# A change to a kernel

A Trainium2 kernel in raw Bass. Each change is traced through the code before it is run; then its result is given, and at the end why.

## The inputs

From the reference program:

~~~python
kernel_name = 'mk_adaln_d2_jaxref_r4_8c1d48'
~~~

The reference program's inputs, by name, type and shape:

~~~text
L0_attn_x: float32 [8, 512, 256]
L0_attn_wq: float32 [256, 256]
L0_attn_wk: float32 [256, 256]
L0_attn_wv: float32 [256, 256]
L0_attn_wproj: float32 [256, 256]
L0_attn_g_rms: float32 [16]
L0_ffn_w1_w: float32 [1024, 256]
L0_ffn_w1_s: float32 [1024]
L0_ffn_w2_w: float32 [1024, 256]
L0_ffn_w2_s: float32 [1024]
L0_ffn_h1_w: float32 [1024, 1024]
L0_ffn_h1_s: float32 [1024]
L0_ffn_h2_w: float32 [1024, 1024]
L0_ffn_h2_s: float32 [1024]
L0_ffn_w3_w: float32 [256, 1024]
L0_ffn_w3_s: float32 [256]
L0_c: float32 [8, 256]
L0_wmod: float32 [256, 1536]
L1_attn_Wq: float32 [16, 256, 16]
L1_attn_bq: float32 [16, 16]
L1_attn_Wk: float32 [16, 256, 16]
L1_attn_bk: float32 [16, 16]
L1_attn_Wv: float32 [16, 256, 16]
L1_attn_bv: float32 [16, 16]
L1_attn_Wo: float32 [16, 16, 256]
L1_attn_bo: float32 [16, 256]
L1_attn_gate: float32 [16]
L1_ffn_ln_g: float32 [256]
L1_ffn_ln_b: float32 [256]
L1_ffn_attn_w: float32 [256, 256]
L1_ffn_attn_b: float32 [256]
L1_ffn_gate_w: float32 [256, 8]
L1_ffn_w1: float32 [8, 256, 1024]
L1_ffn_b1: float32 [8, 1024]
L1_ffn_w2: float32 [8, 1024, 256]
L1_ffn_b2: float32 [8, 256]
L1_ffn_next_w: float32 [256, 256]
L1_ffn_next_b: float32 [256]
L1_c: float32 [8, 256]
L1_wmod: float32 [256, 1536]
~~~

## The kernel

This version passes the check below. Parts that the changes do not touch are left out, as marked.

~~~python
import math
from contextlib import ExitStack
import concourse.bass as bass
import numpy as np
# ... lines 5 to 10 stand in the diff
B, T, C, H, HD = 8, 512, 256, 16, 16
TT = T // 128
FT = C // 128
# ... lines 14 to 20 left out
FW = (2 * FT + 2 * 8 + 2) * 1024 // 32
# ... lines 22 to 25 left out
class Batch:
    def __init__(self, table, b, i=None, par=None):
# ... lines 28 to 38 left out
        self.order = {n: k for k, n in enumerate(self.slot.values())}
# ... lines 40 to 43 left out
        full, last = len(every), n_of(True, True, False)
        if static and b <= 0:
            self.base = before0 * (b + 1)
        elif static and b == B:
            self.base = before1 + full * (B - 2) + last
# ... lines 49 to 68 left out
    def sem(name):
        taken.append(nc.alloc_semaphore(name=prefix + name))
        return taken[-1]
# ... lines 72 to 75 left out
def by_token(tile):
    return tile[:, :, :].rearrange("p f t -> p (f t)").rearrange("p (t c) -> p t c", t=TT)
# ... lines 78 to 99 left out
MLP_AT = dict(X=230, W=246, TA0=244, TA1=245, STAT=247, GUESS=249, XN=251, TB0=256, TB1=258)
# ... lines 101 to 112 left out
def attention(nc, layer, d, keep, ahead=None):
# ... lines 114 to 132 left out
    with ExitStack() as ctx:
        pre = f"A{layer}_"
        sb = lambda n, s, t=F32: ctx.enter_context(nc.sbuf_tensor(pre + n, s, t))
        pb = lambda n, s, t=F32: ctx.enter_context(nc.psum_tensor(pre + n, s, t))
        sem = phase_semaphores(nc, ctx, pre)
        mod = keep["mod"]
        xt = sb("xt", [128, TT, C]) if L0 else by_token(keep["rare"])
        st6, mv, fence = sb("st6", [128, TT, 6]), sb("mv", [128, TT, 2]), sb("fence", [128, 1])
# ... lines 141 to 147 left out
        X = pb("X", [128, T])
# ... lines 149 to 203 left out
        def sync_steps(sp):
# ... lines 205 to 227 left out
            def store_part(i):
                sp.wait_ge(f_low, i + 1)
                sp.dma_start(d["w_hi"][i, :, :], f_hi[:, i % 2, :]).then_inc(f_st[i % 2], 16)
                sp.dma_start(d["w_lo"][i, :, :], f_lo[:, i % 2, :]).then_inc(f_st[i % 2], 16)
# ... lines 232 to 253 left out
            def step(p):
# ... lines 255 to 271 left out
                if L0 and p == 0:
                    for n in range(2):
                        sp.dma_start(xT[n][:, :, :], d["x_feat"][n, :, :].rearrange("(f p) t -> p f t", p=128)).then_inc(xT_ld[n], 16)
# ... lines 275 to 306 left out
                if b is not None:
                    sp.wait_ge(*out("P1" if L0 else "YT1", b))
                    sp.dma_start(d["x_out"][b, :, :].rearrange("(f p) t -> p f t", p=128),
                                 (xT[b % 2] if L0 else yT)[:, :, :]).then_inc(x_st[b % 2], 16)
# ... lines 311 to 324 left out
        def gpsimd_steps(pool):
# ... lines 326 to 342 left out
            def weight_part(i):
# ... lines 344 to 350 left out
                nc.gpsimd.tensor_tensor(f_lo[:, i % 2, :], src, hi, ALU.subtract).then_inc(f_low, 1)
            def root_of(v, guess_, work, out, chain, done):
# ... lines 353 to 356 left out
                nc.gpsimd.tensor_scalar(work, work, -0.5, 1.5, ALU.mult, ALU.add).then_inc(chain, 1)
# ... lines 358 to 402 left out
            def step(p):
# ... lines 404 to 406 left out
                for f in range(FT):
                    n = at(p, "HL", f)
                    if n is not None:
                        pool.wait_ge(h_high, FT * n + f + 1)
                        nc.gpsimd.tensor_tensor(tile("hl", n)[:, f, :], tile("hf", n)[:, f, :], tile("hh", n)[:, f, :], ALU.subtract).then_inc(h_low, 1)
# ... lines 412 to 418 left out
                if L0:
# ... lines 420 to 423 left out
                    for h in range(2):
                        n = at(p, "VAR", h)
                        if n:
                            pool.wait_ge(q_sum, TT * n + 2 * h + 2)
                            nc.gpsimd.tensor_scalar(rv[:, :], rv[:, :], 1.0 / HD, EPS, ALU.mult, ALU.add).then_inc(q_var, 1)
# ... lines 429 to 437 left out
                    for f in range(FT):
                        b = at(p, f"YT{f}", late=2)
                        if b is not None:
# ... lines 441 to 443 left out
                            nc.gpsimd.tensor_tensor(yTl[:, f, :], yT[:, f, :], yTh[:, f, :], ALU.subtract).then_inc(yT_low, 1)
                    if p in STAGE_AT:
                        weight_part(STAGE_AT.index(p))
                else:
                    for i in range(4):
                        n = at(p, f"QK{i}", late=2)
                        if n is not None:
# ... lines 451 to 454 left out
                            nc.gpsimd.tensor_tensor(tr[2 * (i // 2) + 1][:, i % 2, :], tile("qkf", n)[:, i % 2, :],
                                                    tr[2 * (i // 2)][:, i % 2, :], ALU.subtract).then_inc(qk_low, 1)
            def finish():
                if L0:
                    pool.wait_ge(f_flag, 1)
                    nc.gpsimd.partition_all_reduce(f_red[:, 1:2], f_red[:, 0:1], 128, bass.bass_isa.ReduceOp.max).then_inc(f_all, 1)
                    pool.wait_ge(f_all, 1)
                    nc.gpsimd.tensor_copy(keep["flag"][:, :], f_red[:, 1:2]).then_inc(f_int, 1)
                    pool.wait_ge(f_int, 1)
# ... lines 464 to 615 left out
        def vector_steps(dve):
            gb = lambda a: a.unsqueeze(1).to_broadcast([128, TT, a.shape[-1]])
            hd2 = HD // 2
            def split_weights():
                if not L0:
                    dve.wait_ge(b_high, 1)
                    nc.vector.scalar_tensor_tensor(out=bl[:, :], in0=bf[:, :], scalar=WS, in1=b2[0:1, :],
                                                   op0=ALU.mult, op1=ALU.subtract).then_inc(b_low, 1)
                dve.wait_ge(w_high, 1)
                nc.vector.scalar_tensor_tensor(out=wl[:, :, :], in0=w_st[:, :, :], scalar=WS, in1=wh[:, :, :],
                                               op0=ALU.mult, op1=ALU.subtract).then_inc(w_split, 1)
# ... lines 627 to 632 left out
            def split_projection():
                dve.wait_ge(w_high, 2)
                nc.vector.scalar_tensor_tensor(out=wp_l[:, :, :], in0=wp_st[:, :, :], scalar=WS, in1=wp_h[:, :, :],
                                               op0=ALU.mult, op1=ALU.subtract).then_inc(w_split, 1)
            def root_first(h):
# ... lines 638 to 644 left out
                nc.vector.scalar_tensor_tensor(out=rr[:, :], in0=work, scalar=1.5, in1=rln[:, 1, :],
                                               op0=ALU.add, op1=ALU.mult).then_inc(q_newton_v, 1)
                dve.wait_ge(q_newton_v, NEWTON * h + 3)
            def rotate_first(tt):
# ... lines 649 to 667 left out
                nc.vector.tensor_tensor(qo[:, tt % 2, :], ro_v[:, 0, :], ro_v[:, 1, :], ALU.add).then_inc(q_rot_v, 1)
            def modulation(i):
# ... lines 670 to 675 left out
                for a in (1, 4):
                    if m0 <= 2 * a < m1:
                        scale = mod[:, l, :, 2 * a:2 * a + 2]
                        nc.vector.tensor_scalar(scale, scale, 1.0, None, ALU.add).then_inc(gated, 1)
                        n += 1
                for a in (2, 5):
# ... lines 682 to 692 left out
                    nc.vector.scalar_tensor_tensor(out=gate, in0=sign, scalar=-1.0, in1=gate, op0=ALU.add, op1=ALU.mult
                                                   ).then_inc(gated, 1)
                    n += 4
            def maximum(n):
# ... lines 697 to 704 left out
                nc.vector.tensor_reduce(M[G % 2][:, tt, o:o + 1], SM[:, n % 2, :], AX, ALU.max, negate=True).then_inc(max_s, 1)
            def out_of_bank(name, n):
                if name[0] == "P":
# ... lines 708 to 710 left out
                    nc.vector.scalar_tensor_tensor(out=xT[n % 2][:, f, :], in0=X[:, :], scalar=mod[:, layer, n, 4 + f:5 + f],
                                                   in1=xT[n % 2][:, f, :], op0=ALU.mult, op1=ALU.add).then_inc(out(name, n)[0], 1)
                elif name[0] == "H":
# ... lines 714 to 717 left out
                    elif n >= 1:
                        dve.wait_ge(lo_st, 32 * n)
                    nc.vector.tensor_copy(features(n, i)[:, :, :], bank(name, n).bitcast(F16).rearrange("p (a t) -> p a t", a=2)).then_inc(out(name, n)[0], 1)
            def step(p):
# ... lines 722 to 737 left out
                if not L0 and G is not None:
                    dve.wait_ge(y_sq, G + 1)
                    nc.vector.tensor_reduce(keep["norm2"][:, G, :], ysq[:, :].rearrange("p (t d) -> p t d", d=HD), AX, ALU.add
# ... lines 741 to 747 left out
                if n is not None:
# ... lines 749 to 752 left out
                    for tt in range(TT):
                        nc.vector.bn_aggr(mv[:, tt, :], st6[:, tt, :]).then_inc(agg, 1)
                if L0:
                    for tt in range(TT):
                        n = at(p, "SUM", tt)
                        if n is not None:
# ... lines 759 to 762 left out
                            k = 2 * H * (tt % 2)
                            nc.vector.tensor_reduce(rv[:, k:k + 2 * H], sq[:, tt % 2, :].rearrange("p (h d) -> p h d", d=HD),
                                                    AX, ALU.add).then_inc(q_sum, 1)
# ... lines 766 to 772 stand in the diff
                name, n = jobs.get(p - 1, ("", 0))
                if name[0:1] == "P":
                    out_of_bank(name, n)
# ... lines 776 to 786 left out
                if L0:
                    for h in range(2):
                        if at(p, "VAR", h) == 0:
                            dve.wait_ge(q_sum, 2 * h + 2)
                            dve.wait_ge(const, 2)
                            nc.vector.scalar_tensor_tensor(out=rv[:, :], in0=rv[:, :], scalar=1.0 / HD, in1=eps[:, :],
                                                           op0=ALU.mult, op1=ALU.add).then_inc(q_var, 1)
# ... lines 794 to 798 left out
            def finish():
                if L0:
                    dve.wait_ge(f_seen, 4 * B)
                    nc.vector.tensor_reduce(f_red[:, 0:1], f_max[:, :], AX, ALU.max).then_inc(f_rows, 1)
                    dve.wait_ge(f_rows, 1)
                    nc.vector.tensor_scalar(f_red[:, 0:1], f_red[:, 0:1], 0.0, None, ALU.is_gt).then_inc(f_flag, 1)
            return step, finish
        def tensor_steps(pe):
            id32, id16 = keep["id32"], keep["id16"]
            def product(out, todo, first, last):
                for n_, (a, c) in enumerate(todo):
                    ins = nc.tensor.matmul(out, a, c, start=first and n_ == 0, stop=last and n_ == len(todo) - 1)
                return ins
            def job(name, n):
# ... lines 813 to 815 left out
                elif L0 and (name, n) in shared:
# ... lines 817 to 838 left out
                elif name in ("T0", "T1"):
# ... lines 840 to 843 left out
                elif name[:2] == "QK" and L0:
                    hh, hl = tile("hh", n), tile("hl", n)
                    tt = int(name[2])
                    t_ = slice(tt * 128, tt * 128 + 128)
                    for f in range(FT):
                        pe.wait_ge(h_low, FT * n + f + 1)
                        ins = product(to, ((hh[:, f, t_], wh[:, f, 0:2 * C]), (hh[:, f, t_], wl[:, f, 0:2 * C]),
                                                (hl[:, f, t_], wh[:, f, 0:2 * C])), f == 0, f == FT - 1)
                elif name[:2] == "QK":
# ... lines 853 to 859 left out
                elif name[0] == "V":
                    hh, hl = tile("hh", n), tile("hl", n)
                    for h in range(2):
                        tt = 2 * int(name[1]) + h
                        t_ = slice(tt * 128, tt * 128 + 128)
# ... lines 865 to 975 left out
        xT = [sb("xT0", [128, FT, T]), keep["rare"]] if L0 else None
# ... lines 977 to 994 left out
        later.update(xn=xn_, hf=hf_, hh=hh_, hl=hl_, qkf=qkf_, tr=tr_)
        f_hi, f_lo = (sb("f_hi", [128, 2, FW], F16), sb("f_lo", [128, 2, FW], F16)) if L0 else (None, None)
        f_max, f_red = (sb("f_max", [128, 4 * B]), sb("f_red", [128, 2])) if L0 else (None, None)
# ... lines 998 to 1011 left out
        def _(sp):
# ... lines 1013 to 1016 left out
            for p in range(BEGIN, END):
                step(p)
                if L0 and p == MLP_AT["X"]:
# ... lines 1020 to 1026 left out
        def _(pool):
            start, step, finish = gpsimd_steps(pool)
# ... lines 1029 to 1036 left out
            finish()
# ... lines 1038 to 1056 left out
        def _(dve):
            step, finish = vector_steps(dve)
            if L0:
                statistics, normalise = ahead["vector"](dve)
            for p in range(BEGIN, END):
                step(p)
                if L0 and p == MLP_AT["STAT"]:
                    statistics(xt)
# ... lines 1065 to 1067 left out
            finish()
# ... lines 1069 to 1083 left out
HM = HID // 128
HS = 64.0
BLOCKS = 3 * HM + FT
def mlp0(nc, d, keep, stay):
    table = mlp_slots()
    with ExitStack() as ctx:
        sb = lambda n, s, t=F32: ctx.enter_context(nc.sbuf_tensor("B_" + n, s, t))
        pb = lambda n, s, t=F32: ctx.enter_context(nc.psum_tensor("B_" + n, s, t))
        sem = phase_semaphores(nc, ctx, "B_")
        xT, hh, hl = [stay("xT0", [128, FT, T])], [stay("hh0", [128, FT, T], F16)], [stay("hl0", [128, FT, T], F16)]
        NW = (2 * FT * HID + 2 * HM * HID + HM * C) // FW
        W0 = 6
        wh0 = stay("wh0", [128, W0 * FW], F16)
        sv, s3 = stay("sv", [128, 4, HM]), stay("s3", [128, FT])
# ... lines 1098 to 1103 stand in the diff
        x_ld = [sem(f"x_ld{k}") for k in range(2)]
        ot_st, row_st = keep["ot_st"], keep["row_st"]
        row_mm, row_s = sem("row_mm"), sem("row")
# ... lines 1107 to 1114 left out
        before = Batch(table, -1)
        def load_input(sp, k):
            sp.dma_start(xT[k.pn][:, :, :], d["x1"][one(k.b + 1), :, :].rearrange("o (f p) t -> p (o f) t", p=128)
                         ).then_inc(x_ld[k.pn], 16)
        def load_high(sp, part):
            c0, c1 = ((0, 6), (6, 18), (18, 30), (30, 32))[part]
            to = wh0[:, :] if part == 0 else wh[:, (c0 - W0) * FW:(c1 - W0) * FW]
            sp.dma_start(to.rearrange("p (c n) -> p c n", n=FW), d["w_hi"][c0:c1, :, :].rearrange("c p n -> p c n")
                         ).then_inc(wh_ld[part], 16)
        def low_half(pool, k, f, hf):
            pool.wait_ge(job_out, k.job(f"TB{f}n"))
            nc.gpsimd.tensor_tensor(hl[k.pn][:, f, :], hf[:, f, :], hh[k.pn][:, f, :], ALU.subtract).then_inc(h_low, 1)
# ... lines 1127 to 1143 left out
        def statistics(dve, k, xtok):
            n = k.b + 1
            dve.wait_ge(job_out, k.job("TA1n"))
            for tt in range(TT):
                nc.vector.bn_stats(st6[:, tt, :], xtok[:, tt, :]).then_inc(bns, 1)
            dve.wait_ge(bns, n * TT + TT)
            nc.vector.memset(fence[:, :], 0.0)
            for tt in range(TT):
                nc.vector.bn_aggr(mv[:, tt, :], st6[:, tt, :]).then_inc(agg, 1)
            dve.wait_ge(agg, n * TT + TT)
            nc.vector.tensor_scalar(ve[:, :], mv[:, :, 1], EPS, None, ALU.add).then_inc(ve_s, 1)
            nc.vector.tensor_copy(cur[:, :], keep["mod"][:, 0, one(n), :].rearrange("p o c -> p (o c)")).then_inc(cur_s, 1)
        def normalise(dve, k, xtok, xn):
# ... lines 1157 to 1163 left out
            nc.vector.scalar_tensor_tensor(out=rstd[:, :], in0=lnr[:, 2, :], scalar=1.5, in1=lnr[:, 1, :],
                                           op0=ALU.add, op1=ALU.mult).then_inc(newton, 1)
            dve.wait_ge(newton, (n + 1) * NEWTON)
            for tt in range(TT):
                nc.vector.tensor_scalar(xn[:, tt, :], xtok[:, tt, :], mv[:, tt, 0:1], rstd[:, tt:tt + 1],
                                        ALU.subtract, ALU.mult).then_inc(xn_s, 1)
# ... lines 1170 to 1187 left out
        def tensor_ahead(pe):
            def tokens(i, bank):
                if i == 0:
                    pe.wait_ge(x_ld[before.pn], 16)
                turn_tokens(xT[before.pn], i, bank)
# ... lines 1193 to 1201 left out
        xo = sb("xo", [128, FT, T])
# ... lines 1203 to 1213 left out
        PA, PD, X = pb("PA", [128, 4, T]), pb("PD", [128, 2, T]), pb("X", [128, T])
# ... lines 1215 to 1299 left out
        def _(dve):
            dve.wait_ge(row_mm, 1)
            nc.vector.tensor_copy(mrow[:, :], X[:, 0:128]).then_inc(row_s, 1)
# ... lines 1303 to 1305 left out
            def body(k):
                b = k.b
                n = b + 1
                for s in range(BLOCKS):
# ... lines 1310 to 1323 left out
                    if s < NA:
# ... lines 1325 to 1337 left out
                        nc.vector.scalar_tensor_tensor(out=Hl[w][:, m, :], in0=src, scalar=HS, in1=Hh[w][:, m, :],
                                                       op0=ALU.mult, op1=ALU.subtract).then_inc(split, 1)
# ... lines 1340 to 1351 left out
        def _(pe):
# ... lines 1353 to 1356 left out
            nc.tensor.transpose(X[:, 0:128], mods[:, 12 * B - 32:24 * B], id32[:, :]).then_inc(row_mm, 1)
# ... lines 1358 to 1371 left out
            def one_pass(k, lows):
                b = k.b
                n = b + 1
                def job(name):
# ... lines 1376 to 1383 left out
                    if name == "TA0n":
                        pe.wait_ge(x_ld[k.pn], 16 * (k.hp + 2))
                    if name == "O0p":
                        pe.wait_ge(d_out, ND * b)
                    turn_tokens(xo if name[0] == "O" else xT[k.pn], i, X[:, :])
                for s in range(BLOCKS + 1):
# ... lines 1390 to 1403 left out
                    elif k.att:
                        def of(s_):
# ... lines 1406 to 1409 left out
                        if s < BLOCKS:
                            out, name, cols, m, lay, _d = of(s)
# ... lines 1412 to 1420 left out
                        last = s - 1 >= HM
                        same = s < BLOCKS and s % HM != 0
                        if last and (same or s == BLOCKS):
                            finish(k, of, s - 1, lows)
                        nxt_first = s % HM == HM - 1 and s < NA
                        if nxt_first:
                            finish(k, of, s, lows)
# ... lines 1428 to 1431 left out
            def finish(k, of, s_, lows):
                out, name, cols, m, lay, done = of(s_)
                if m == 0:
                    pe.wait_ge(split, NA * k.b + (HM * lay + HM))
                src = lay % 2
                gemm(out, name, cols, m, range(HM - 2, HM), lambda kt: Hh[src][:, kt, :],
                     lambda kt: Hl[src][:, kt, :], lows, False, True).then_inc(done, 1)
# ... lines 1439 to 1447 left out
E8 = 8
# ... lines 1449 to 1451 left out
def experts(nc, d, keep):
    NA = HM
    with ExitStack() as ctx:
        sb = lambda n, s, t=F32: ctx.enter_context(nc.sbuf_tensor("D_" + n, s, t))
        pb = lambda n, s, t=F32: ctx.enter_context(nc.psum_tensor("D_" + n, s, t))
        sem = phase_semaphores(nc, ctx, "D_")
# ... lines 1458 to 1468 left out
        eb = sb("eb", [128, E8, HM + FT])
        w_st = sb("w_st", [128, 2, FT * HID])
        eh = [sb(f"eh{k}", [128, 2, FT * HID], F16) for k in range(2)]
        el = [sb(f"el{k}", [128, 2, FT * HID], F16) for k in range(2)]
        yT = [sb(f"yT{k}", [128, FT, 2, EH]) for k in range(2)]
# ... lines 1474 to 1480 stand in the diff
        rstd = sb("rstd", [128, TT])
        ht, xn = sb("ht", [128, TT, C]), sb("xn", [128, TT, C])
        hTb = sb("hTb", [128, FT, T])
        h2h, h2l = sb("h2h", [128, FT, T], F16), sb("h2l", [128, FT, T], F16)
        gf = sb("gf", [128, FT, T])
        gh, gl = sb("gh", [128, FT, T], F16), sb("gl", [128, FT, T], F16)
# ... lines 1487 to 1493 stand in the diff
        gcol_s, bsum, bob_s, bT_mm, bT_s = (sem(n) for n in ("gcol", "bsum", "bob_s", "bT_mm", "bT"))
        row_high, row_low, row_ld = sem("row_high"), sem("row_low"), sem("row_ld")
        cw_sc, cw_high, cw_low, ones_s = sem("cw_sc"), sem("cw_high"), sem("cw_low"), sem("ones_s")
        w_ld = [sem(f"w_ld{k}") for k in range(2)]
        y_ld = [sem(f"y_ld{k}") for k in range(2)]
        x_ld = [sem(f"x_ld{k}") for k in range(2)]
        r_ld = [sem(f"r_ld{k}") for k in range(3)]
        e_high, e_low = sem("e_high"), sem("e_low")
        y_sc, y_high, y_low, z_mm, z_sc, x3_s = (sem(n) for n in ("y_sc", "y_high", "y_low", "z_mm", "z_sc", "x3"))
        bns, agg, ve_s, guess, newton, u_s, h_s, xn_s = (sem(n) for n in ("bns", "agg", "ve", "guess", "newton", "u", "h", "xn"))
        th_mm, th_out, td_mm, h2_high, h2_low = (sem(n) for n in ("th_mm", "th_out", "td_mm", "h2_high", "h2_low"))
        g_mm, gf_s, g_high, g_low = (sem(n) for n in ("g_mm", "gf", "g_high", "g_low"))
        a_mm, a_out, high, split = sem("a_mm"), sem("a_out"), sem("high"), sem("split")
        w2_mm, y2_s, y2_out, y2_low = sem("w2_mm"), sem("y2_s"), sem("y2_out"), sem("y2_low")
        n_mm, of_s, og_s, x4_s, o_st = sem("n_mm"), sem("of"), sem("og"), sem("x4"), sem("o_st")
        block = ctx.enter_context(nc.Block())
        def halves(e):
            return e // 2, e // 2 + 4, slice((e % 2) * EH, (e % 2) * EH + EH)
        def bodies(body):
            for b in range(-1, E8 + 1):
                body(b, b + 1 if b + 1 < E8 else None, b if 0 <= b < E8 else None, b - 1 if b >= 1 else None)
        @block.sync
        def _(sp):
# ... lines 1517 to 1520 left out
            def load_x(e):
                if e >= 2:
                    sp.wait_ge(y_low, FT * (e - 1))
                q0, q1, t_ = halves(e)
                sp.wait_ge(keep["y_st"][q1 % 2], 16 * (q1 // 2 + 1))
                for f in range(FT):
                    for a, q in enumerate((q0, q1)):
                        sp.dma_start(yT[e % 2][:, f, a, :], d["y"][q, f * 128:f * 128 + 128, t_]).then_inc(y_ld[e % 2], 16)
                if e >= 2:
                    sp.wait_ge(x3_s, 2 * (e - 1))
                for a, q in enumerate((q0, q1)):
                    sp.dma_start(x2t[e % 2][:, 2 * a:2 * a + 2, :], d["x2_tok"][q, t_, :].rearrange("(t p) c -> p t c", p=128)
                                 ).then_inc(x_ld[e % 2], 16)
            def load_rows(j):
                if j == 0:
                    sp.wait_ge(keep["row_st"], 16)
                if j >= 3:
                    sp.wait_ge(x4_s, 2 * (2 * (j - 3) + 2))
                for a, q in enumerate((j, j + 4)):
# ... lines 1540 to 1552 left out
            load_w(0, 1)
            sp.dma_start(eb[:, :, :], d["eb"].rearrange("e p f -> p e f")).then_inc(c_ld[6], 16)
            sp.wait_ge(row_low, 1)
# ... lines 1556 to 1561 stand in the diff
                    if n >= 2:
                        load_x(n)
# ... lines 1564 to 1577 stand in the diff
        def _(pool):
            nc.gpsimd.memset(ones[:, :], 1.0).then_inc(ones_s, 1)
            nc.gpsimd.memset(ones2[:, :], 1.0).then_inc(ones_s, 1)
            nc.gpsimd.memset(power[:, :], -0.5).then_inc(ones_s, 1)
            pool.wait_ge(ones_s, 3)
            def prepare(e):
                for f in range(FT):
                    pool.wait_ge(y_high, FT * e + f + 1)
                    nc.gpsimd.tensor_tensor(yl[:, f, :], yT[e % 2][:, f, :, :].rearrange("p a t -> p (a t)"), yh[:, f, :],
# ... lines 1587 to 1598 stand in the diff
                nc.gpsimd.tensor_tensor(r0[:, :], ve[:, :], power[:, :], ALU.pow).then_inc(guess, 1)
                pool.wait_ge(guess, nth + 1)
                nc.gpsimd.tensor_tensor(rt[:, :], r0[:, :], r0[:, :], ALU.mult).then_inc(newton, 1)
# ... lines 1602 to 1604 left out
                nc.gpsimd.tensor_scalar(rt[:, :], rt[:, :], -0.5, 1.5, ALU.mult, ALU.add).then_inc(newton, 1)
                pool.wait_ge(newton, k + 3)
                nc.gpsimd.tensor_tensor(rstd[:, :], rt[:, :], r0[:, :], ALU.mult).then_inc(newton, 1)
            prepare(0)
            def body(b, e, a, m):
                if a is not None:
# ... lines 1611 to 1633 stand in the diff
        def _(act):
            nc.scalar.activation(keep["norm2"][:, :, :], keep["norm2"][:, :, :], ACT.Sqrt).then_inc(root, 1)
            act.wait_ge(c_ld[7], 16)
# ... lines 1637 to 1660 left out
            def weights(e, half):
                act.wait_ge(w_ld[half], 16 * (e + 1))
                if e >= 2:
                    if half == 0:
                        act.wait_ge(a_mm, NA * (e - 1))
                    else:
                        act.wait_ge(w2_mm, FT * (e - 1))
                for c in range(2):
                    o = c * HID
                    nc.scalar.activation(eh[e % 2][:, half, o:o + HID], w_st[:, half, o:o + HID], ACT.Copy, scale=WS
                                         ).then_inc(e_high, 1)
            def gelus(a, ss):
                for s in ss:
# ... lines 1674 to 1679 left out
                    nc.scalar.activation(af[:, s % 4, :], PA[:, s % 4, :], ACT.Gelu, bias=eb[:, a, s:s + 1], scale=1 / WS
# ... lines 1681 to 1686 left out
            def body(b, e, a, m):
# ... lines 1688 to 1691 left out
                if e is not None:
                    weights(e, 0)
                if m is not None:
                    for f in range(FT):
                        act.wait_ge(w2_mm, FT * m + f + 1)
                        if m >= 1:
                            act.wait_ge(y2_low, FT * (m - 1) + f + 1)
                            act.wait_ge(n_mm, 2 * m)
                        sc = 1 / (WS * HS)
                        bias = eb[:, m, HM + f:HM + f + 1]
                        nc.scalar.activation(y2f[:, f, :], PW[:, f, :], ACT.Identity, bias=bias, scale=sc).then_inc(y2_s, 1)
                        nc.scalar.activation(y2h[:, f, :], PW[:, f, :], ACT.Identity, bias=bias, scale=sc).then_inc(y2_out, 1)
                if a is not None:
                    gelus(a, (0, 1))
# ... lines 1706 to 1716 stand in the diff
                if e is not None:
                    for f in range(FT):
                        act.wait_ge(th_mm, FT * e + f + 1)
# ... lines 1720 to 1723 left out
                        nc.scalar.activation(hTb[:, f, :], X[:, f, :], ACT.Identity, bias=bT[:, f:f + 1]).then_inc(th_out, 1)
                    weights(e, 1)
                if a is not None:
                    gelus(a, (5, 6, 7))
                if e is not None:
                    for f in range(FT):
# ... lines 1730 to 1732 left out
                        nc.scalar.activation(h2h[:, f, :], X[:, f, :], ACT.Copy).then_inc(h2_high, 1)
                if b + 2 < E8:
# ... lines 1735 to 1737 left out
        def _(dve):
# ... lines 1739 to 1746 left out
            nc.vector.tensor_copy(rowf[:, 0, :], X[0:1, 1, 0:C]).then_inc(bob_s, 1)
# ... lines 1748 to 1752 left out
            nc.vector.tensor_reduce(gsc[:, :], selw[:, 1, :, :], AX, ALU.add).then_inc(gsel, 1)
            dve.wait_ge(root, 1)
            nc.vector.tensor_reduce(nsum[:, :].rearrange("p (g j) -> p g j", j=HG),
                                    keep["norm2"][:, :, :].rearrange("p (b g) (t j) -> p g j b t", g=NG, j=HG),
                                    mybir.AxisListType.XY, ALU.add).then_inc(nred, 1)
            dve.wait_ge(ntot, 1)
            nc.vector.tensor_scalar(rinv[:, :], X[:, 0, 0:H], 1.0 / (B * T), 1e-5, ALU.mult, ALU.max).then_inc(ninv, 1)
# ... lines 1760 to 1765 left out
            nc.vector.tensor_reduce(rsc[:, :], selw[:, 0, :, :], AX, ALU.add).then_inc(nsel, 1)
            dve.wait_ge(c_ld[5], 16)
            dve.wait_ge(bT_mm, 1)
            nc.vector.tensor_tensor(bT[:, :], PW[:, 0, 0:FT], vec[:, 2, :], ALU.add).then_inc(bT_s, 1)
            dve.wait_ge(row_high, 1)
            nc.vector.scalar_tensor_tensor(out=rowl[:, :, :], in0=rowf[:, :, :], scalar=WS, in1=row2[0:1, :, :],
                                           op0=ALU.mult, op1=ALU.subtract).then_inc(row_low, 1)
            dve.wait_ge(cw_high, 1)
            nc.vector.scalar_tensor_tensor(out=wsl[:, :, :, :].rearrange("p a k n -> p (a k n)"),
                                           in0=wsm[:, :, :, :].rearrange("p a k n -> p (a k n)"), scalar=WS,
                                           in1=wsh[:, :, :, :].rearrange("p a k n -> p (a k n)"),
                                           op0=ALU.mult, op1=ALU.subtract).then_inc(cw_low, 1)
            def weights(e, half):
                for c in range(2):
                    o = c * HID
                    dve.wait_ge(e_high, 4 * e + 2 * half + c + 1)
                    nc.vector.scalar_tensor_tensor(out=el[e % 2][:, half, o:o + HID], in0=w_st[:, half, o:o + HID],
                                                   scalar=WS, in1=eh[e % 2][:, half, o:o + HID],
                                                   op0=ALU.mult, op1=ALU.subtract).then_inc(e_low, 1)
            def statistics(src, nth, ready):
                for tt in range(TT):
                    ready(tt)
                    nc.vector.bn_stats(st6[:, tt, :], src[:, tt, :]).then_inc(bns, 1)
                dve.wait_ge(bns, TT * (nth + 1))
                nc.vector.memset(fence[:, :], 0.0)
                for tt in range(TT):
                    nc.vector.bn_aggr(mv[:, tt, :], st6[:, tt, :]).then_inc(agg, 1)
                dve.wait_ge(agg, TT * (nth + 1))
                nc.vector.tensor_scalar(ve[:, :], mv[:, :, 1], EPS, None, ALU.add).then_inc(ve_s, 1)
            def splits(a, ss):
                for s in ss:
# ... lines 1797 to 1800 left out
                    nc.vector.scalar_tensor_tensor(out=Hl[:, s, :], in0=af[:, s % 4, :], scalar=HS, in1=Hh[:, s, :],
                                                   op0=ALU.mult, op1=ALU.subtract).then_inc(split, 1)
            def body(b, e, a, m):
                if a is not None:
                    for f in range(FT):
# ... lines 1806 to 1808 left out
                        nc.vector.scalar_tensor_tensor(out=gf[:, f, :], in0=X[:, f, :], scalar=1 / WS, in1=hTb[:, f, :],
                                                       op0=ALU.mult, op1=ALU.add).then_inc(gf_s, 1)
                if e is not None:
                    R = rows[(e // 2) % 3]
# ... lines 1813 to 1832 stand in the diff
                    for tt in range(TT):
                        dve.wait_ge(u_s, TT * e + tt + 1)
                        nc.vector.scalar_tensor_tensor(out=ht[:, tt, :], in0=ht[:, tt, :], scalar=rstd[:, tt:tt + 1],
                                                       in1=R[:, tt // 2, SB, :], op0=ALU.mult, op1=ALU.add).then_inc(h_s, 1)
                if a is not None:
# ... lines 1838 to 1843 stand in the diff
                    for tt in range(TT):
                        nc.vector.tensor_scalar(xn[:, tt, :], ht[:, tt, :], mv[:, tt, 0:1], rstd[:, tt:tt + 1],
                                                ALU.subtract, ALU.mult).then_inc(xn_s, 1)
                if a is not None:
                    splits(a, (2, 3, 4))
                if e is not None:
                    weights(e, 1)
                if a is not None:
                    splits(a, (5, 6))
                if e is not None:
                    for f in range(FT):
                        dve.wait_ge(h2_high, FT * e + f + 1)
                        nc.vector.tensor_tensor(h2l[:, f, :], X[:, f, :], h2h[:, f, :], ALU.subtract).then_inc(h2_low, 1)
# ... lines 1857 to 1860 left out
        def _(pe):
# ... lines 1862 to 1864 left out
            nc.tensor.matmul(X[0:1, 1, 0:C], gcol[:, :], bo[:, :], start=True, stop=True).then_inc(bsum, 1)
            pe.wait_ge(c_ld[4], 16)
            pe.wait_ge(c_ld[5], 16)
            for f in range(FT):
                for kt in range(FT):
                    ins = nc.tensor.matmul(PW[:, 0, f:f + 1], wsm[:, 1, kt, f * 128:f * 128 + 128], vec[:, 1, kt:kt + 1],
# ... lines 1871 to 1874 left out
            nc.tensor.matmul(X[:, 0, 0:H], ones[:, :], nsum[:, :], start=True, stop=True).then_inc(ntot, 1)
            pe.wait_ge(cw_low, 1)
            pe.wait_ge(row_ld, 16)
            def product(out, wh_, wl_, xh, xl, kts=range(FT), start=True, stop=True):
                ops = [(a(kt), c(kt)) for kt in kts for a, c in ((wh_, xh), (wh_, xl), (wl_, xh))]
                for n_, (a, c) in enumerate(ops):
                    ins = nc.tensor.matmul(out, a, c, start=start and n_ == 0, stop=stop and n_ == len(ops) - 1)
                return ins
            def token_rows(out, xh, xl, which, q, row):
                for t in range(2):
                    o = out[:, t * C:t * C + C]
                    t_ = slice((2 * q + t) * 128, (2 * q + t) * 128 + 128)
                    nc.tensor.matmul(o, ones2[:, :], row2[:, row, :], start=True, stop=False)
                    ops = [(a[:, kt, t_], c[:, which, kt, :]) for kt in range(FT)
                           for a, c in ((xh, wsh), (xl, wsh), (xh, wsl))]
                    for n_, (a, c) in enumerate(ops):
                        ins = nc.tensor.matmul(o, a, c, start=False, stop=n_ == len(ops) - 1)
                return ins
            def first(a, ss):
                for s in ss:
# ... lines 1895 to 1900 left out
                    w = lambda t_: lambda kt: t_[a % 2][:, 0, kt * HID + s * 128:kt * HID + s * 128 + 128]
                    product(PA[:, s % 4, :], w(eh), w(el), lambda kt: gh[:, kt, :], lambda kt: gl[:, kt, :]).then_inc(a_mm, 1)
            def second(m, c):
                if c == 0:
                    pe.wait_ge(e_low, 4 * m + 4)
                    if m >= 1:
                        pe.wait_ge(of_s, 2 * m)
                pe.wait_ge(split, NA * m + 2 * c + 2)
                for f in range(FT):
                    w = lambda t_: lambda kt: t_[m % 2][:, 1, kt * C + f * 128:kt * C + f * 128 + 128]
                    ins = product(PW[:, f, :], w(eh), w(el), lambda kt: Hh[:, kt, :], lambda kt: Hl[:, kt, :],
# ... lines 1912 to 1914 left out
            def last(m):
                for q in range(2):
                    pe.wait_ge(y2_low, FT * (m + 1))
                    token_rows(PW[:, q, :], y2h, y2l, 2, q, 1).then_inc(n_mm, 1)
            def project(e, q):
# ... lines 1920 to 1922 left out
                elif q == 0:
# ... lines 1924 to 1926 left out
                token_rows(X[:, q, :], yh, yl, 0, q, 0).then_inc(z_mm, 1)
            def turn(e, src, ready, free, done):
                for f in range(FT):
                    pe.wait_ge(ready, TT * (e + 1))
                    pe.wait_ge(free, 2 * e + f + 1)
                    for tt in range(TT):
                        ins = nc.tensor.transpose(X[:, f, tt * 128:tt * 128 + 128], src[:, tt, f * 128:f * 128 + 128], id32[:, :])
                    ins.then_inc(done, 1)
            def gate(e):
                for f in range(FT):
                    pe.wait_ge(h2_low, FT * (e + 1))
                    w = lambda t_: lambda kt: t_[:, 1, kt, f * 128:f * 128 + 128]
                    product(X[:, f, :], w(wsh), w(wsl), lambda kt: h2h[:, kt, :], lambda kt: h2l[:, kt, :]).then_inc(g_mm, 1)
# ... lines 1940 to 1962 left out
        sb = lambda n, s, t=F32: ctx.enter_context(nc.sbuf_tensor(n, s, t))
        keep = {"id32": sb("id32", [128, 128]), "id16": sb("id16", [128, 128], F16),
                "mod": sb("mod", [128, 2, B, 12]),
                "norm2": sb("norm2", [128, B * NG, H]),
                "flag": sb("flag", [128, 1], mybir.dt.int32),
                "rare": sb("rare", [128, FT, T]), "last": sb("last", [128, FT, T])}
# ... lines 1969 to 1971 left out
        sem = phase_semaphores(nc, ctx, "S_")
# ... lines 1973 to 2045 left out
~~~

## The check

Each version is built for the chip and then run in the instruction-level simulator with its race detector on. The run must end, and the outputs must be finite and agree with the reference within bounds. A version can fail by a data race, a semaphore race, a deadlock, NaN or inf, wrong values, a read of memory that it has not written, or a refusal by the build. The simulator fills memory that was never written with NaN and refuses most reads of bytes that still belong to an earlier tile.

## Change 1, to the kernel above

~~~diff
--- before.py
+++ after.py
@@ -5,6 +5,7 @@
 from concourse import mybir
 F32 = mybir.dt.float32
 F16 = mybir.dt.float16
+I32 = mybir.dt.int32
 ACT = mybir.ActivationFunctionType
 ALU = mybir.AluOpType
 AX = mybir.AxisListType.X
@@ -766,7 +767,7 @@
                     if p - 3 in STAGE_AT:
                         i = STAGE_AT.index(p - 3)
                         dve.wait_ge(f_low, i + 1)
-                        nc.vector.tensor_reduce(f_max[:, i:i + 1], f_lo[:, i % 2, :], AX, ALU.max, apply_absolute_value=True
+                        nc.vector.tensor_reduce(f_max[:, i:i + 1], f_lo[:, i % 2, :].bitcast(I32), AX, ALU.max, apply_absolute_value=True
                                                 ).then_inc(f_seen, 1)
                 maximum(2 * p + AHEAD)
                 maximum(2 * p + AHEAD + 1)
@@ -1098,6 +1099,7 @@
         cur, gcur = stay("cur", [128, 12]), stay("gcur", [128, 12])
         st6, mv, fence = stay("st6", [128, TT, 6]), stay("mv", [128, TT, 2]), stay("fence", [128, 1])
         ve, lnr, rstd = stay("ve", [128, TT]), stay("lnr", [128, 3, TT]), stay("rstd", [128, TT])
+        keep["spare"], keep["spare2"] = xT[0], wh0
         off = {"w1": 0, "w2": FT * HID, "h1": 2 * FT * HID, "h2": (2 * FT + HM) * HID, "w3": (2 * FT + 2 * HM) * HID}
         wh_ld = [sem(f"wh_ld{k}") for k in range(4)]
         wl_ld, s_ld, s_scaled = sem("wl_ld"), sem("s_ld"), sem("s_scaled")
@@ -1474,7 +1476,7 @@
         yh, yl = sb("yh", [128, FT, T], F16), sb("yl", [128, FT, T], F16)
         x2t = [by_token(keep["rare"]), sb("x2t1", [128, TT, C])]
         rows = [sb(f"rows{k}", [128, 2, NROWS, C]) for k in range(3)]
-        x3 = [sb(f"x3{k}", [128, TT, C]) for k in range(3)]
+        x3 = [sb(f"x3{k}", [128, TT, C]) for k in range(3)] + [by_token(keep["spare"])]
         st6, mv, fence = sb("st6", [128, TT, 6]), sb("mv", [128, TT, 2]), sb("fence", [128, 1])
         ve, r0, rt = sb("ve", [128, TT]), sb("r0", [128, TT]), sb("rt", [128, TT])
         power = sb("power", [128, TT])
@@ -1487,7 +1489,8 @@
         af = sb("af", [128, 4, T])
         Hh, Hl = sb("Hh", [128, HM, T], F16), sb("Hl", [128, HM, T], F16)
         y2f, y2h, y2l = sb("y2f", [128, FT, T]), sb("y2h", [128, FT, T], F16), sb("y2l", [128, FT, T], F16)
-        xo = by_token(keep["last"])
+        other = keep["spare2"][:, 0:TT * C * 2].bitcast(F32).rearrange("p (t c) -> p t c", t=TT)
+        xo = [by_token(keep["last"]), other]
         PA, PW, X = pb("PA", [128, 4, T]), pb("PW", [128, 2, T]), pb("X", [128, 2, T])
         c_ld = [sem(f"c_ld{k}") for k in range(8)]
         root, nred, ntot, ninv, nsel, gsel = (sem(n) for n in ("root", "nred", "ntot", "ninv", "nsel", "gsel"))
@@ -1556,6 +1559,12 @@
             sp.dma_start(row2[1:2, :, :], rowl[:, :, :]).then_inc(row_ld, 16)
             load_x(1)
             load_rows(1)
+            def store(m):
+                q0, q1, t_ = halves(m)
+                for q_, q in enumerate((q0, q1)):
+                    sp.wait_ge(x4_s, 2 * m + q_ + 1)
+                    sp.dma_start(d["out"][q, t_, :].rearrange("(t p) c -> p t c", p=128),
+                                 xo[m % 2][:, 2 * q_:2 * q_ + 2, :]).then_inc(o_st, 16)
             def body(b, e, a, m):
                 n = b + 2
                 if n < E8:
@@ -1564,14 +1573,12 @@
                     if n % 2 == 0 and n >= 4:
                         load_rows(n // 2)
                     load_w(n, 0)
-                if m is not None:
-                    q0, q1, t_ = halves(m)
-                    for q_, q in enumerate((q0, q1)):
-                        sp.wait_ge(x4_s, 2 * m + q_ + 1)
-                        sp.dma_start(d["out"][q, t_, :].rearrange("(t p) c -> p t c", p=128),
-                                     xo[:, 2 * q_:2 * q_ + 2, :]).then_inc(o_st, 16)
+                if m is not None and m >= 1:
+                    store(m - 1)
                 if n < E8:
                     load_w(n, 1)
+                if m == E8 - 1:
+                    store(m)
             bodies(body)
             sp.wait_ge(o_st, 32 * E8)
         @block.gpsimd
@@ -1587,12 +1594,18 @@
                                             ALU.subtract).then_inc(y_low, 1)
             def finish(m):
                 for q in range(2):
-                    v = xo[:, 2 * q:2 * q + 2, :]
+                    v = xo[m % 2][:, 2 * q:2 * q + 2, :]
                     pool.wait_ge(of_s, 2 * m + q + 1)
                     nc.gpsimd.tensor_tensor(v, v, rows[(m // 2) % 3][:, q, GB, :].unsqueeze(1).to_broadcast([128, 2, C]),
                                             ALU.mult).then_inc(og_s, 1)
                     pool.wait_ge(og_s, 2 * m + q + 1)
-                    nc.gpsimd.tensor_tensor(v, v, x3[m % 3][:, 2 * q:2 * q + 2, :], ALU.add).then_inc(x4_s, 1)
+                    nc.gpsimd.tensor_tensor(v, v, x3[m % 4][:, 2 * q:2 * q + 2, :], ALU.add).then_inc(x4_s, 1)
+            def add_tokens(e, q):
+                if q == 0:
+                    pool.wait_ge(x_ld[e % 2], 32 * (e // 2 + 1))
+                pool.wait_ge(z_sc, 2 * e + q + 1)
+                v = x3[e % 4][:, 2 * q:2 * q + 2, :]
+                nc.gpsimd.tensor_tensor(v, v, x2t[e % 2][:, 2 * q:2 * q + 2, :], ALU.add).then_inc(x3_s, 1)
             def root_of(nth):
                 k = 4 * nth
                 pool.wait_ge(ve_s, nth + 1)
@@ -1611,23 +1624,21 @@
                     for f in range(FT):
                         pool.wait_ge(g_high, FT * a + f + 1)
                         nc.gpsimd.tensor_tensor(gl[:, f, :], gf[:, f, :], gh[:, f, :], ALU.subtract).then_inc(g_low, 1)
+                if m is not None and m >= 1:
+                    finish(m - 1)
+                for q in range(2):
+                    if e is not None:
+                        add_tokens(e, q)
+                    if m is not None and q == 0:
+                        for f in range(FT):
+                            pool.wait_ge(y2_out, FT * m + f + 1)
+                            nc.gpsimd.tensor_tensor(y2l[:, f, :], y2f[:, f, :], y2h[:, f, :], ALU.subtract).then_inc(y2_low, 1)
                 if e is not None:
-                    for q in range(2):
-                        if q == 0:
-                            pool.wait_ge(x_ld[e % 2], 32 * (e // 2 + 1))
-                        pool.wait_ge(z_sc, 2 * e + q + 1)
-                        v = x3[e % 3][:, 2 * q:2 * q + 2, :]
-                        nc.gpsimd.tensor_tensor(v, v, x2t[e % 2][:, 2 * q:2 * q + 2, :], ALU.add).then_inc(x3_s, 1)
                     root_of(2 * e)
-                if m is not None:
-                    for f in range(FT):
-                        pool.wait_ge(y2_out, FT * m + f + 1)
-                        nc.gpsimd.tensor_tensor(y2l[:, f, :], y2f[:, f, :], y2h[:, f, :], ALU.subtract).then_inc(y2_low, 1)
-                if e is not None:
                     root_of(2 * e + 1)
                 if b + 2 < E8:
                     prepare(b + 2)
-                if m is not None:
+                if m == E8 - 1:
                     finish(m)
             bodies(body)
         @block.scalar
@@ -1706,11 +1717,11 @@
                 if m is not None:
                     for q in range(2):
                         act.wait_ge(n_mm, 2 * m + q + 1)
-                        if m >= 1:
-                            act.wait_ge(o_st, 32 * m)
-                        else:
+                        if m >= 2:
+                            act.wait_ge(o_st, 32 * (m - 1))
+                        elif m == 0:
                             act.wait_ge(keep["y_st"][1], 16 * B // 2)
-                        nc.scalar.activation(xo[:, 2 * q:2 * q + 2, :].rearrange("p t c -> p (t c)"), PW[:, q, :], ACT.Gelu,
+                        nc.scalar.activation(xo[m % 2][:, 2 * q:2 * q + 2, :].rearrange("p t c -> p (t c)"), PW[:, q, :], ACT.Gelu,
                                              scale=1 / WS).then_inc(of_s, 1)
                 if a is not None:
                     gelus(a, (2, 3, 4))
@@ -1813,20 +1824,19 @@
                     if e % 2 == 0:
                         j = e // 2
                         dve.wait_ge(r_ld[j % 3], 32 * (j // 3 + 1))
-                    if e >= 3:
-                        dve.wait_ge(x4_s, 2 * (e - 2))
-                    weights(e, 0)
+                    if e >= 4:
+                        dve.wait_ge(x4_s, 2 * (e - 3))
                     for q in range(2):
                         dve.wait_ge(z_mm, 2 * e + q + 1)
                         nc.vector.scalar_tensor_tensor(
-                            out=x3[e % 3][:, 2 * q:2 * q + 2, :], in0=X[:, q, :].rearrange("p (t c) -> p t c", t=2),
+                            out=x3[e % 4][:, 2 * q:2 * q + 2, :], in0=X[:, q, :].rearrange("p (t c) -> p t c", t=2),
                             scalar=1 / WS, in1=R[:, q, GA, :].unsqueeze(1).to_broadcast([128, 2, C]),
                             op0=ALU.mult, op1=ALU.mult).then_inc(z_sc, 1)
-                    statistics(x3[e % 3], 2 * e, lambda tt: dve.wait_ge(x3_s, 2 * e + tt // 2 + 1))
+                    statistics(x3[e % 4], 2 * e, lambda tt: dve.wait_ge(x3_s, 2 * e + tt // 2 + 1))
                     if e >= 1:
                         dve.wait_ge(th_mm, FT * e)
                     for tt in range(TT):
-                        nc.vector.scalar_tensor_tensor(out=ht[:, tt, :], in0=x3[e % 3][:, tt, :], scalar=mv[:, tt, 0:1],
+                        nc.vector.scalar_tensor_tensor(out=ht[:, tt, :], in0=x3[e % 4][:, tt, :], scalar=mv[:, tt, 0:1],
                                                        in1=R[:, tt // 2, CB, :], op0=ALU.subtract, op1=ALU.mult
                                                        ).then_inc(u_s, 1)
                     dve.wait_ge(newton, 4 * (2 * e) + 4)
@@ -1838,6 +1848,7 @@
                     splits(a, (0, 1))
                 if e is not None:
                     statistics(ht, 2 * e + 1, lambda tt: dve.wait_ge(h_s, TT * e + tt + 1))
+                    weights(e, 0)
                     if e >= 1:
                         dve.wait_ge(td_mm, FT * e)
                     dve.wait_ge(newton, 4 * (2 * e + 1) + 4)
~~~

### Trace

1. The hunks in diff order.
 - `I32` is defined.
 - The `f_max` reduction now reads `f_lo[:, i % 2, :].bitcast(I32)`.
 - `mlp0` publishes `xT[0]` as `keep["spare"]` and `wh0` as `keep["spare2"]`.
 - `x3` grows to four tiles, the fourth on spare.
 - `xo` becomes a pair: `last`, and an F32 view of spare2.
 - SP: a `store(m)` helper; expert m-1 is stored one body later, and the last expert at the end.
 - Pool: `finish` moves one body later, `add_tokens` is factored out, and the `y2l` subtraction moves between q=0 and q=1.
 - ACT: the `o_st` wait is loosened to `32 * (m - 1)`, and `xo[m % 2]` is written.
 - DVE: `x3[e % 4]`, the `x4_s` wait loosened to `2 * (e - 3)`, and `weights(e, 0)` moved after the second statistics.

2. The bitcast. FW = (4 + 16 + 2) * 1024 / 32 = 704 f16, which is 352 int32. The slot offset is 704 * 2 = 1408 bytes, a multiple of 4. The reader still waits for `f_low >= i + 1`, so the bytes are written. Is the flag still right? Equal operands subtract to +0, an all-zero word. Any other word has a nonzero magnitude after conversion to fp32, so `is_gt 0.0` still sees it. A residual rounded to -0.0 would only raise the flag, and the flag feeds a path that uses the lows. The Trainium skill does not say whether the builder objects to an absolute value on an int32 input; nothing printed refuses it.

3. Spare shapes. `xT[0]` is [128, 2, 512] F32, and `by_token` gives [128, 4, 256]: 1024 elements, a match. `wh0` has 6 * 704 = 4224 f16. The view takes 4 * 256 * 2 = 2048 f16, which is 1024 F32 or 4096 bytes, and fits. Do these bytes still belong to the two tensors in `experts`? They come from `stay`, whose definition is left out, so their lifetime is not visible. It is named apart from the phase's `sb`, which agrees with an outer lifetime but does not prove it. First accesses in `experts` are writes: ACT into `xo[1]` at m=1, DVE into `x3[3]` at e=3.

4. The `x3` ring. At body b, e = b+1, a = b, m = b-1. DVE writes `x3[e % 4]` after `x4_s >= 2 * (e - 3)`.
 - At e=4 that is 2: expert 0 is finished, the earlier owner of slot 0.
 - At e=7 it is 8: experts 0 to 3 are finished; expert 3 owned slot 3.

 Pool runs `finish(m - 1)` at body b. For e=4 (b=3, m=2) it runs `finish(1)`, while `finish(0)` ran at b=2, so the wait can be met. Slot 1 read by `finish(1)` differs from slot 0 being written. `x4_s` has one incrementer, Pool, in order. The ring closes.

5. Rows. `load_rows(3)` on SP at b=4 waits for `x4_s >= 4`, that is `finish(1)`, run by Pool at b=3. Slot 0 held j=0, experts 0 and 1. This closes too.

6. Does the moved `weights(e, 0)` make a cycle? `e_low` still counts half 0 before half 1. Its consumers are PE's work for expert e in the next two bodies and, presumably in the left-out `load_w`, SP's reload of `w_st`. SP at body b may hold at `load_w(n, 0)` until DVE reaches the new place. What DVE needs before that includes `x3_s`, `newton` and ACT's gelus, which rest on loads issued in earlier SP bodies. No cycle is seen in printed lines.

7. The Pool order: `add_tokens(e, 0)`, then `y2l` waiting for `y2_out`, then `add_tokens(e, 1)`. `y2_out` comes from ACT after `w2_mm` for m, which rests on `split` values of expert m from the preceding body. DVE's part for q=1 waits for `z_mm` only, not for Pool. PE's body order is left out, so the absence of a cycle is not fully provable, but no printed wait closes one. ACT overwrites `y2f` after `y2_low` for m-1, and `y2h` after `n_mm >= 2 * m`; both hold.

8. The output stores. SP issues `store(m - 1)` in the body of m, and ACT refills `xo[m % 2]` at m under `act.wait_ge(o_st, 32 * (m - 1))`. Each store makes two DMAs, each `.then_inc(o_st, 16)`, so store(k) adds 32. Take m=2, b=3. ACT waits for 32, meaning store(0) complete, before overwriting `xo[0]`. Which increments can have happened by then?
 - store(0) is issued by SP at b=2, after `x4_s >= 1` and `>= 2`.
 - store(1) is issued by SP at b=3, after `x4_s >= 3` and `>= 4`. Those come from Pool's `finish(1)`, which needs `of_s >= 3` and `>= 4`, signalled by ACT in body b=2.

 So store(1) needs nothing from ACT's wait at m=2. It can be issued before that wait is met.

9. Is store(0) forced to finish before store(1) starts? The waits on `o_st` are ACT's and the final `sp.wait_ge(o_st, 32 * E8)`. ACT at m=1 has no `o_st` wait: the branches are `m >= 2` and `m == 0`. SP between the two stores runs loads and their waits, and the printed ones name `y_low`, `x3_s`, `keep["y_st"]` and `x4_s`; `load_w` guards a weight stage and its body is left out. `x4_s` proves Pool's arithmetic, not a store. Nothing printed orders the two stores' completions.

10. Does issue from one SP queue order them? The Trainium skill's DMA page says completion is not FIFO per issuing engine, and that with two DMAs in flight on one semaphore a wait can pass on the later DMA's early engine completions; it asks for one semaphore per in-flight slot. Here 32 can be reached with early engine completions of store(1) q=0 in place of some of store(0) q=1's, with store(0) q=1 still reading `xo[0][:, 2:4, :]`. ACT then writes those bytes.

11. A middle and a last trip. At m=5, ACT waits for 128 (stores 0 to 3), while store(4), issued in the same body after `finish(4)`, adds to the same count. At m=7 it waits for 192, with store(6) free to run. The pattern holds for every m from 2 to 7. Before the change ACT waited for `32 * m`, and store(m) could not exist until ACT wrote that expert, so only the wanted increments were possible. The same file's `x_st[b % 2]` and `f_st[i % 2]` give each slot its own semaphore; the new `xo` ring keeps a single one.

12. Weighing. Reductions, shapes and the `x3` ring close; the lifetime of `stay` and PE's order cannot be seen. The definite fault is the single `o_st` over two buffers: from m=2 ACT's wait can be met by increments of either store. The simulator's order-based detector should report this as a semaphore race regardless of actual timings. The resulting overwrite of `xo` during a store is the same fault's data-race side, ranked second because it follows from the ambiguous wait.

Verdict before the run: it fails with a semaphore race (chance of passing: 9 in 100).

### Result

The version failed with a semaphore race.

~~~text
SemaphoreRace: SP (I-22221) increments semaphore 211:D_o_st from 32 to 48 and is not ordered after Activation (I-22964)'s wait for it >= 32, which can be met by SP (I-22204) (incremented it to 16), SP (I-22206) (incremented it to 32) and also by SP (I-22206) (incremented it to 32) and this update: on hardware the wait may pass after either.
~~~

## Trying a fix

Steps 8 to 10 found this. SP I-22204 and I-22206 are store(0)'s two DMAs, I-22221 is store(1)'s first (32 to 48), and Activation I-22964 is the `o_st >= 32` wait at m=2. Each `xo` slot needs its own count.

~~~diff
--- before.py
+++ after.py
@@ -1509,5 +1509,6 @@
         a_mm, a_out, high, split = sem("a_mm"), sem("a_out"), sem("high"), sem("split")
         w2_mm, y2_s, y2_out, y2_low = sem("w2_mm"), sem("y2_s"), sem("y2_out"), sem("y2_low")
-        n_mm, of_s, og_s, x4_s, o_st = sem("n_mm"), sem("of"), sem("og"), sem("x4"), sem("o_st")
+        n_mm, of_s, og_s, x4_s = sem("n_mm"), sem("of"), sem("og"), sem("x4")
+        o_st = [sem(f"o_st{k}") for k in range(2)]
         block = ctx.enter_context(nc.Block())
         def halves(e):
@@ -1565,5 +1566,5 @@
                     sp.wait_ge(x4_s, 2 * m + q_ + 1)
                     sp.dma_start(d["out"][q, t_, :].rearrange("(t p) c -> p t c", p=128),
-                                 xo[m % 2][:, 2 * q_:2 * q_ + 2, :]).then_inc(o_st, 16)
+                                 xo[m % 2][:, 2 * q_:2 * q_ + 2, :]).then_inc(o_st[m % 2], 16)
             def body(b, e, a, m):
                 n = b + 2
@@ -1581,5 +1582,6 @@
                     store(m)
             bodies(body)
-            sp.wait_ge(o_st, 32 * E8)
+            for k in range(2):
+                sp.wait_ge(o_st[k], 32 * (E8 // 2))
         @block.gpsimd
         def _(pool):
@@ -1719,5 +1721,5 @@
                         act.wait_ge(n_mm, 2 * m + q + 1)
                         if m >= 2:
-                            act.wait_ge(o_st, 32 * (m - 1))
+                            act.wait_ge(o_st[m % 2], 32 * (m // 2))
                         elif m == 0:
                             act.wait_ge(keep["y_st"][1], 16 * B // 2)
~~~

At m=2 the slot 0 count reaches 32 only through store(0); store(2) follows Activation's write. At m=7 slot 1 needs 96, from stores 1, 3 and 5. Both slots end at 128. The risks are one extra semaphore, a use of `o_st` in a left-out line, and a later fault in the new rings or outputs hidden by this stop. The printed waits close, so a pass is likely. Chance of passing: 86 in 100.

The patched version passed the check.

The pass confirms that with one count per slot no `o_st` wait can be met by the other slot's store; the patched version was not run on a chip. It cures the fault and keeps the store of m-1 beside the write of m into the other slot. It costs one semaphore more. The pass covers the change as a whole, so it proves none of its other hunks by itself.

## Why change 1 failed

A wait for a count is sound when any increment it does not count is ordered after the wait, or after the increments that it counts. The rule is that of the simulator's race detector. Here store(1)'s increments are ordered neither after ACT's wait at m=2 nor after the completion of store(0). Before the change ACT waited for `32 * m` with one buffer, and store(m) needed ACT's own output for m, so no later increment could intrude.

A chip could be harmed (not run): the Trainium skill's DMA page says a later DMA's early engine completions can fill the count, so ACT could overwrite `xo[0]` while store(0) still reads it.

The trace in hindsight. The forecast was right, by the true cause. Steps 8 and 9 decided it, and they hold. The counts in step 11 also hold: 128 at m=5 and 192 at m=7.

Steps 6 and 7 rested on the left-out `load_w` and PE's order, step 3 on the left-out `stay`, and step 2 on the builder accepting an absolute value over int32. The patched version keeps all of these and passes, so in the check those doubts close. The `xo` overwrite ranked second in step 12 is removed by the same per-slot waits.

To carry over. When an output buffer becomes a ring and its refill wait is loosened by one turn, check whether the next slot's DMA can raise the same semaphore before that wait passes and before the counted DMAs have completed. One semaphore per slot removes the fault; issuing the next slot's DMA only after the counted ones have completed would satisfy the rule too.
